# A change to a kernel

A Trainium2 kernel in raw Bass. Each change is traced through the code before it is run; then its result is given, and at the end why.

## The inputs

From the reference program:

~~~python
kernel_name = 'mk_decoder_postln_d1_seqx_r8_0b9aef'
~~~

The reference program's inputs, by name, type and shape:

~~~text
x: float32 [16, 256, 128]
ctx_1024: float32 [16, 1601, 128]
L0_attn_Wr: float32 [128, 128]
L0_attn_Wk: float32 [128, 128]
L0_attn_Wv: float32 [128, 128]
L0_attn_Wo: float32 [128, 128]
L0_attn_decay: float32 [128]
L0_attn_ln_w: float32 [128]
L0_xattn_Wq: float32 [128, 1024]
L0_xattn_bq: float32 [1024]
L0_xattn_Wk: float32 [128, 1024]
L0_xattn_bk: float32 [1024]
L0_xattn_Wv: float32 [128, 1024]
L0_xattn_bv: float32 [1024]
L0_xattn_Wo: float32 [1024, 128]
L0_xattn_bo: float32 [128]
L0_ffn_Wr: float32 [128, 8]
L0_ffn_W1: float32 [8, 128, 512]
L0_ffn_W2: float32 [8, 512, 128]
~~~

## The kernel

This version passes the check below. Parts that the changes do not touch are left out, as marked.

~~~python
from contextlib import ExitStack
import concourse.bass as bass
from concourse import mybir
# ... lines 4 to 9 stand in the diff
AX = mybir.AxisListType
HELD = 1
class Chain:
    def __init__(self, eng, sem):
        self.eng, self.sem, self.base, self.steps = eng, sem, 0, 0
# ... lines 15 to 25 left out
SLOTS_A_BATCH = 8
V_FILLS = 7
# ... lines 28 to 33 stand in the diff
    return f"rows{key[-1]}" if key[0] in ("s", "mx") else "all"
def value_fills(s):
    group = s // 2 + 1
    return [("v", group, n) for n in (range(V_FIRST, V_FILLS) if s % 2 else range(V_FIRST))]
def batch_fills(kind):
    more = kind != "last"
    fills = []
    put = lambda owner, *key: fills.append((key, owner))
    def maximum(r, unit, h):
        put("dve", "mx", r, *unit, h)
    if kind == "start":
# ... lines 45 to 54 left out
        for c in range(4):
            put("dve", "k", 1, c)
        put("dve", "q", 1)
# ... lines 58 to 64 stand in the diff
        return fills
    for s in range(SLOTS_A_BATCH):
        following, after = s < 7 or more, s < 6 or more
        for i, unit in enumerate(MAX_UNITS):
# ... lines 69 to 95 left out
def owned(kind, upto=None):
# ... lines 97 to 100 left out
class Batch:
    def __init__(self, kind, b, batches):
        self.kind, self.b = kind, b
# ... lines 104 to 106 left out
        before = phases[kind]
        self.before = before[-1] if before else None
        self.start = {of: sum(owned(k)[of] for k in before) for of in owned("start")}
    def n(self, a_pair, s, c):
        return self.b * (SLOTS_A_BATCH * a_pair) + (s * a_pair + c)
# ... lines 112 to 122 left out
    def full(self, *key):
        return self._count(maker(key), *self.find(*key))
    def freed(self, *key):
        own, place = self.find(*key)
        owner = FILLS[self._kind(own)][place][1]
        return owner, self._count(owner, own, place)
    def bank(self, *key):
        return RING[(self._count("all fills", *self.find(*key)) - 1) % len(RING)]
# ... lines 131 to 136 left out
def wait(eng, sem, count):
    if not isinstance(count, int) or count > 0:
        eng.wait_ge(sem, count)
def decoder_layer(nc, x, ctx, Wr, Wk, Wv, Wo, decay, ln_w, xWq, xbq, xWk, xbk, xWv, xbv, xWo, xbo,
                  fWr, fW1, fW2, out):
    B, T, D = x.shape
    KEYS = ctx.shape[1]
    AD = xWq.shape[1]
    DH = 64
    H = AD // DH
    NJ = H // 2
    QT = T // P
    KT = -(-KEYS // P)
    KREM = KEYS - (KT - 1) * P
    NT = B * QT
    E = fWr.shape[1]
    F = fW1.shape[2]
    FC = F // P
    CAP = max(-(-B * T // E), 1)
    ST = CAP // P
    SLOTS = E * CAP
    AB = B // 2
    ATILES = 2 * QT
    AN = 2 * T
    SCALE = DH ** -0.5
# ... lines 162 to 165 left out
    WID = [CH, CH, CH, CH + 2]
    KPAD = KEYS + 1
# ... lines 168 to 173 stand in the diff
    xe_dram = nc.dram_tensor("slots_in", [SLOTS, RW], F32, kind="Internal").ap()
    shift_dram = nc.dram_tensor("row_shifts", [2, 2 * QT, P], F32, kind="Internal").ap()
    with ExitStack() as stack:
        def sb(name, shape, dt=F32):
            return stack.enter_context(nc.sbuf_tensor(name, shape, dt))
        def sem(name):
            return stack.enter_context(nc.semaphore(name))
        ps = stack.enter_context(nc.psum_tensor("ps", [P, 8, 512], F32))
        ident = sb("ident", [P, P])
        ones = sb("ones", [P, P])
        tri = sb("tri", [P, P])
# ... lines 185 to 193 stand in the diff
        w_half = sb("w_half", [P, 4])
        w_nhalf = sb("w_nhalf", [P, 4])
        decay_c = sb("decay_c", [P, 1])
        dec = sb("dec", [P, 4])
# ... lines 198 to 204 stand in the diff
        wv_lo = sb("wv_lo", [P, AD], F32R)
        wo_rows = sb("wo_rows", [P, NJ, P])
        bq_c = sb("bq_c", [P, NJ])
# ... lines 208 to 216 left out
        x1T_all = sb("x1T_all", [P, B * T])
        prob_T = sb("prob_T", [P, 2, KT, T])
# ... lines 219 to 224 left out
        hrow = sb("hrow", [P, 4, P])
        x1s = sb("x1s", [P, 4, P])
        x1Ts = sb("x1Ts", [P, AN])
        ms = sb("ms", [P, 4])
        rms = sb("rms", [P, 4])
        stats = sb("stats", [P, 4, 6])
        mv = sb("mv", [P, 4, 2])
        ve = sb("ve", [P, 4])
        rstd = sb("rstd", [P, 4])
        pad = sb("pad", [P, 4])
        ctx_raw = sb("ctx_raw", [P, KT, P])
        ctx_hi = sb("ctx_hi", [P, KPAD], F32R)
# ... lines 237 to 242 stand in the diff
        shift = sb("shift", [P, T], F32R)
        mx = sb("mx", [P, QT, 2, 4])
# ... lines 245 to 250 stand in the diff
        heads_raw = sb("heads_raw", [P, T])
        x2_rows = sb("x2_rows", [P, QT, RW])
        stats2 = sb("stats2", [P, QT, 6])
# ... lines 254 to 260 stand in the diff
        dest = sb("dest", [P, NT], I32)
# ... lines 262 to 267 stand in the diff
        at_weights = [decays[:, e * EW:(e + 1) * EW] for e in range(2)]
        at_weights += [region[:, (e - 2) * EW:(e - 1) * EW] for e in range(2, E)]
        w1_sb = [w[:, 0:F] for w in at_weights]
        w2_sb = [w[:, F:EW].rearrange("p (c d) -> p c d", d=P) for w in at_weights]
        XE, XT = E * ST * RW, 2 * CAP
        assert XE + XT + 2 * ST * P <= 2 * KT * 2 * P
        xe = spare[:, 0:XE].rearrange("p (e t n) -> p e t n", e=E, n=RW)
        xeT = spare[:, XE:XE + XT].rearrange("p (s c) -> p s c", s=2)
        y_rows = spare[:, XE + XT:XE + XT + 2 * ST * P].rearrange("p (s t n) -> p s t n", s=2, n=P)
        h_rows = [xs, xres]
        assert ST == 4 and B * T == 2 * FC * CAP
        hT = x1T_all[:, :].rearrange("p (s f c) -> p s f c", s=2, f=FC)
        x2T = x1Ts[:, 0:T]
        out_rows = x1s[:, 0:QT, :]
        OUT = out.rearrange("b t d -> (b t) d")
# ... lines 283 to 286 left out
        masks_ready = sem("masks_ready")
# ... lines 288 to 294 left out
        w_hi = sem("w_hi")
        w_split = sem("w_split")
# ... lines 297 to 314 left out
        a_x1T_kept = sem("a_x1T_kept")
# ... lines 316 to 318 left out
        ctx_in = sem("ctx_in")
# ... lines 320 to 325 stand in the diff
        ring_dve = sem("ring_dve")
# ... lines 327 to 330 left out
        nm_T_ok = sem("nm_T_ok")
# ... lines 332 to 341 stand in the diff
        o_rows = sem("o_rows")
# ... lines 343 to 347 left out
        c_scatter = sem("c_scatter")
# ... lines 349 to 352 left out
        f_y = sem("f_y")
        f_sum = sem("f_sum")
        f_own = sem("f_own")
        g_var = sem("g_var")
        g_pow = sem("g_pow")
        g_ready = sem("g_ready")
        g_out = [sem(f"g_out{i}") for i in range(2)]
# ... lines 360 to 364 left out
        def _(sp):
# ... lines 366 to 429 left out
            sp.dma_start(xe_dram.rearrange("(s p) d -> p s d", p=P),
                         no_row[:, None, :].broadcast_to([P, SLOTS // P, RW])).then_inc(slots_zeroed, 16)
# ... lines 432 to 442 left out
            def load_weights(e):
                sp.dma_start(w1_sb[e], fW1[e]).then_inc(w_in[e], 16)
# ... lines 445 to 451 stand in the diff
            sp.wait_ge(c_scatter, 16 * NT)
            for e in range(E):
                sp.dma_start(xe[:, e, :, :], xe_dram[e * CAP:(e + 1) * CAP].rearrange("(t p) d -> p t d", p=P))\
                    .then_inc(xe_in[e], 16)
            store_dropped(B - 1)
            sp.wait_ge(o_out, 16 * B)
            for i in range(2):
                sp.wait_ge(g_out[i], 16 * ST * (E // 2))
        @block.gpsimd
        def _(pool):
            for held in (a_x1_kept,):
                pool.sem_inc(held, HELD)
            own = Chain(pool, pool_own)
            nc.gpsimd.memset(no_row[:, 0:D + 1], 0.0).then_inc(consts_ready, 1)
            nc.gpsimd.memset(no_row[:, D + 1:RW].bitcast(I32), NO_TOKEN).then_inc(consts_ready, 1)
            own(nc.gpsimd.memset(ident[:, :], 0.0))
            nc.gpsimd.affine_select(out=ident[:, :], in_=ident[:, :], compare_op=ALU.not_equal, fill=1.0,
                                    base=0, pattern=[[-1, P]], channel_multiplier=1).then_inc(masks_ready, 1)
            own(nc.gpsimd.memset(tri[:, :], 0.0))
            nc.gpsimd.affine_select(out=tri[:, :], in_=tri[:, :], compare_op=ALU.is_ge, fill=1.0,
                                    base=0, pattern=[[-1, P]], channel_multiplier=1).then_inc(masks_ready, 1)
            nc.gpsimd.memset(ones[:, :], 1.0).then_inc(masks_ready, 1)
            nc.gpsimd.memset(minus_half[:, :], -0.5).then_inc(masks_ready, 1)
            nc.gpsimd.iota(token_ids[:, :], pattern=[[P, NT]], base=0, channel_multiplier=1).then_inc(masks_ready, 1)
# ... lines 476 to 481 stand in the diff
            with pool.Fori(0, AB) as i:
                power(rms[:, :], ms[:, :], a_var, i * 2 + 1, a_pow)
                power(rstd[:, :], ve[:, :], a_var, i * 2 + 2, a_pow)
                pool.wait_ge(a_x1, i + 1)
                nc.gpsimd.tensor_copy(x_all[:, bass.ds(i * 4, 4), :], x1s[:, :, :]).then_inc(a_x1_kept, 1)
            def sum_keys(at, s):
# ... lines 488 to 494 stand in the diff
                    if k == 1:
                        op = nc.gpsimd.tensor_tensor(acc[:, :, :], prob_T[:, :, 0, :], prob_T[:, :, 1, :], ALU.add)
                    else:
                        pool.wait_ge(key_sum, at.n(12, s, n))
# ... lines 499 to 501 left out
                    op.then_inc(key_sum, 1)
            def finish_norm(b):
                power(rstd[:, 0:QT], ve[:, 0:QT], b_var, b + 1, b_pow)
                pool.wait_ge(b_pow, b + 1)
                wait(pool, c_scatter, 16 * QT * b)
                for qt in range(QT):
                    nc.gpsimd.tensor_scalar(x2_rows[:, qt, 0:D], hrow[:, qt, :], mv[:, qt, 0:1],
# ... lines 509 to 514 stand in the diff
                wait(pool, o_out, 16 * b)
                for qt in range(QT):
                    last = nc.gpsimd.tensor_scalar(out_rows[:, qt, :], x2_rows[:, qt, 0:D], mv2[:, qt, 0:1],
                                                   rstd2[:, qt:qt + 1], ALU.subtract, ALU.mult)
                last.then_inc(o_rows, 1)
            def to_slots(b):
                if b == 0:
                    pool.wait_ge(slots_zeroed, 16)
                pool.wait_ge(x2_rows_ok, b + 1)
                pool.wait_ge(c_dest, b + 1)
                for qt in range(QT):
                    t = b * QT + qt
                    nc.gpsimd.indirect_dma_start(
                        xe_dram[:, :], bass.IndirectOffsetOnAxis(ap=dest[:, t:t + 1], axis=0), x2_rows[:, qt, :], None,
                        bounds_check=SLOTS - 1, oob_is_err=False).then_inc(c_scatter, 16)
            pool.wait_ge(a_x1T_kept, AB + HELD)
# ... lines 531 to 539 left out
                            to_slots(at.b - 1)
            batch(Batch("first", 0, B))
# ... lines 542 to 560 stand in the diff
                act.sem_inc(held, HELD)
            copy = nc.scalar.copy
# ... lines 563 to 568 stand in the diff
            copy(w_T[:, 0:3, :], ps[:, 0, 0:3 * P].rearrange("p (m n) -> p m n", m=3)).then_inc(setup_ev_act, 1)
            def tokens(i):
                act.wait_ge(a_xT_ps, i + 1 + HELD)
                copy(xT[:, :], ps[:, 0, :]).then_inc(a_xT, 1)
            def keys(i):
                act.wait_ge(a_rkv, i * 3 + 2)
                copy(ksb[:, :], ps[:, 2, :]).then_inc(a_gate, 1)
            def gate(i):
                act.wait_ge(a_rkv, i * 3 + 1)
                nc.scalar.activation(th[:, :], ps[:, 1, :], ACT.Tanh, scale=0.5).then_inc(a_gate, 1)
            def squares(i):
                act.wait_ge(a_y, i + 1)
                act.wait_ge(a_o, i * 2 + HELD)
# ... lines 582 to 601 left out
            keep_x1T(AB - 1)
            def context_high(at, r, n_batches, c):
                tiles = K_CHUNKS[c]
# ... lines 605 to 610 stand in the diff
                                     ACT.Identity, bias=bk_c[:, r % NJ:r % NJ + 1]).then_inc(kh_ok, 1)
            def queries_high(at, r):
                act.wait_ge(ring_full, at.full("q", r))
                nc.scalar.activation(q_hi[r % 2][:, :], ps[:, at.bank("q", r), 0:T], ACT.Identity,
                                     bias=bq_s[:, r % NJ:r % NJ + 1]).then_inc(qh_ok, 1)
            def values_out(at, g, n):
                act.wait_ge(ring_full, at.full("v", g, n))
                if n == 0 and at.kind != "start":
                    if at.kind != "first" or g > 1:
                        act.wait_ge(ring_full, at.full("pv", 2 * g - 3))
                src = ps[:, at.bank("v", g, n), :].rearrange("p (k n) -> p k n", n=2 * P)
                if n < V_FILLS - 1:
                    copy(v_sb[:, g % 2, 2 * n:2 * n + 2, :], src).then_inc(ring_act, 1)
                else:
                    copy(v_sb[0:KREM, g % 2, KT - 1, :], src[0:KREM, 0, :]).then_inc(ring_act, 1)
# ... lines 626 to 655 left out
            def batch(at):
                more = at.kind != "last"
                for s in range(NJ):
                    following, after = s < NJ - 1 or more, s < NJ - 2 or more
                    before = s > 0 or at.kind != "first"
# ... lines 661 to 670 left out
                    if after:
                        queries_high(at, s + 2)
# ... lines 673 to 678 stand in the diff
                        logits_exp(at.b - 1)
                    if before:
                        sums_out(at, s - 1)
                    if following:
# ... lines 683 to 688 stand in the diff
                keys_high(at, 0, c)
            queries_high(at, 0)
# ... lines 691 to 718 left out
        def _(dve):
# ... lines 720 to 751 left out
            own(v.reciprocal(scale_t[:, :, :], inv_scale[:, :, :]))
            own(v.tensor_copy(inv_scale[:, :, :], scale_t[:, :, :]))
# ... lines 754 to 763 stand in the diff
            v.tensor_tensor(bo_all[:, :], ps[:, 6, 0:P], bo_b[:, :], ALU.add).then_inc(tables_dve, 1)
            dve.wait_ge(tables_dve, 1)
            def carry_wait(n=0):
                v.memset(pad[:, n:n + 1], 0.0)
            def moments(tiles):
# ... lines 769 to 771 left out
                carry_wait()
# ... lines 773 to 829 left out
            def context_low(at, r, b, c):
                tiles = K_CHUNKS[c]
                k0, n = tiles[0] * P, sum(P if k < KT - 1 else KREM + 1 for k in tiles)
# ... lines 833 to 838 stand in the diff
                v.scalar_tensor_tensor(k_lo[r % 2][:, cols], ps[:, at.bank("k", r, c), 0:WID[c]],
                                       bk_c[:, r % NJ:r % NJ + 1], k_hi[r % 2][:, cols].bitcast(F32),
                                       ALU.add, ALU.subtract).then_inc(ring_dve, 1)
            def queries_low(at, r):
                dve.wait_ge(qh_ok, at.n(1, r, 1))
                v.scalar_tensor_tensor(q_lo[r % 2][:, :], ps[:, at.bank("q", r), 0:T], bq_s[:, r % NJ:r % NJ + 1],
                                       q_hi[r % 2][:, :].bitcast(F32), ALU.add, ALU.subtract).then_inc(ring_dve, 1)
            def maxima(at, r, units):
                wait(dve, nm_ok, at.n(2, r, 0))
                for c, qt in units:
                    for h in (1, 0):
                        dve.wait_ge(rows_full[h], at.full("mx", r, c, qt, h))
                        v.tensor_reduce(mx[:, qt, h, c:c + 1], ps[:, at.bank("mx", r, c, qt, h), 0:WID[c]],
                                        AX.X, ALU.max).then_inc(ring_dve, 1)
            def row_shift(at, r, qt):
                _, count = at.freed("mx", r, 3, qt, 0)
                dve.wait_ge(ring_dve, count)
                if qt == 0 and at.kind != "start" and (at.kind != "first" or r > 0):
                    dve.wait_ge(shift_sent, at.n(64, r, 0))
                v.tensor_reduce(nm[:, qt:2 * QT:QT], mx[:, qt, :, :], AX.X, ALU.max, negate=True).then_inc(nm_ok, 1)
# ... lines 859 to 864 stand in the diff
                v.reciprocal(rden[:, :], den[:, :]).then_inc(rden_ok, 1)
            def normalise(at, r):
                dve.wait_ge(rden_ok, at.n(1, r, 1))
                _, count = at.freed("pv", r)
                dve.wait_ge(ring_act, count)
                if r == 0 and at.kind != "first":
                    dve.wait_ge(ring_full, at.full("out", -1))
                v.tensor_tensor(heads_T[:, r % NJ, :], heads_raw[:, :], rden[:, :], ALU.mult).then_inc(norm_ok, 1)
            def finish_rows(at, b):
                dve.wait_ge(a_x1_kept, AB + HELD)
                wait(dve, x2_rows_ok, b)
# ... lines 876 to 885 stand in the diff
                last.then_inc(y_own, 1)
                dve.wait_ge(y_own, b * 4 + 2)
                carry_wait()
                for t in range(QT):
                    last = v.bn_aggr(mv[:, t, :], stats[:, t, :])
                last.then_inc(y_own, 1)
                dve.wait_ge(y_own, b * 4 + 3)
# ... lines 893 to 898 stand in the diff
                for t in range(QT):
                    last = v.bn_stats(stats2[:, t, :], x2_rows[:, t, 0:D])
                route(last)
                carry_wait(2)
# ... lines 903 to 905 left out
                v.tensor_scalar(ve2[:, :], mv2[:, :, 1], 1e-5, None, ALU.add).then_inc(o_var, 1)
            over = lambda a: a[:, :, None].broadcast_to([P, QT, E])
            def choose(at, b):
                dve.wait_ge(ring_full, at.full("logits", -1))
                logits = ps[:, at.bank("logits", -1), 0:QT * E].rearrange("p (t e) -> p t e", e=E)
                route(v.tensor_reduce(top[:, :], logits, AX.X, ALU.max))
                wait(dve, c_exp, b)
                route(v.tensor_tensor(lm[:, :, :], logits, over(top), ALU.subtract))
                v.tensor_scalar(rk[:, :, :], lm[:, :, :], 0.0, None, ALU.is_ge).then_inc(ring_dve, 1)
                _, count = at.freed("logits", -1)
# ... lines 916 to 921 left out
            def place(at, b):
# ... lines 923 to 931 left out
                _, count = at.freed("ranks", -1)
# ... lines 933 to 941 left out
            def batch(at):
                more = at.kind != "last"
                for s in range(NJ):
# ... lines 945 to 952 left out
                            row_shift(at, s + 1, 1)
# ... lines 954 to 959 stand in the diff
                        finish_rows(at, at.b - 1)
# ... lines 961 to 966 stand in the diff
                        if s == 4:
# ... lines 968 to 970 left out
            route = Chain(dve, r_own)
# ... lines 972 to 977 stand in the diff
                keys_low(at, 0, c)
# ... lines 979 to 989 left out
            at = Batch("end", B, B)
# ... lines 991 to 1002 stand in the diff
                    last = v.scalar_tensor_tensor(h[:, t, :], ps[:, 6 + e % 2, t * P:t * P + P], xe[:, e, t, D:D + 1],
                                                  xe[:, e, t, 0:D], ALU.mult, ALU.add)
# ... lines 1005 to 1009 left out
                carry_wait()
# ... lines 1011 to 1013 left out
                v.tensor_scalar(ve[:, :], mv[:, :, 1], 1e-5, None, ALU.add).then_inc(g_var, 1)
                dve.wait_ge(g_pow, e + 1)
                if e >= 2:
                    dve.wait_ge(g_out[e % 2], 16 * ST * (e // 2))
                for t in range(ST):
                    last = v.tensor_scalar(y_rows[:, e % 2, t, :], h[:, t, :], mv[:, t, 0:1], rstd[:, t:t + 1],
# ... lines 1020 to 1032 stand in the diff
            last.then_inc(setup_tr, 1)
            pe.wait_ge(weights_in, 16 * 6)
            for j in range(NJ):
# ... lines 1036 to 1083 left out
            def banks_of(at, *keys, also=()):
                products = [at.find(*key) for key in also]
                products += [at.held_by(*key) for key in keys
                             if at.kind != "start" or PLACE["start"][key] >= len(RING)]
                for owner, emptied in (("act", ring_act), ("dve", ring_dve)):
                    count = at.emptied(owner, products)
                    if count is not None:
                        pe.wait_ge(emptied, count)
                return [at.bank(*key) for key in keys]
            def bank_of(at, *key):
                return banks_of(at, key)[0]
            def context(at, r, b, c):
# ... lines 1096 to 1101 left out
                last.then_inc(ring_full, 1)
            def context_read(at, r):
                _, count = at.freed("ctx", r, 3)
                pe.wait_ge(ring_dve, count)
            def keys(at, r, c):
                bank, j = bank_of(at, "k", r, c), r % NJ
                o, cols = ps[:, bank, 0:WID[c]], slice(KEY0[c], KEY0[c] + WID[c])
                mm(o, wk_hi[:, j * P:j * P + P], ctx_hi[:, cols], start=True, stop=False)
                mm(o, wk_hi[:, j * P:j * P + P], ctx_lo[:, cols], start=False, stop=False)
                mm(o, wk_lo[:, j * P:j * P + P], ctx_hi[:, cols], start=False, stop=True).then_inc(ring_full, 1)
# ... lines 1112 to 1119 stand in the diff
                for i, k in enumerate(tiles):
                    rows = P if k < KT - 1 else KREM
                    o, cols = ps[0:rows, bank, i * 2 * P:(i + 1) * 2 * P], slice(k * P, k * P + rows)
# ... lines 1123 to 1125 left out
                last.then_inc(ring_full, 1)
# ... lines 1127 to 1131 left out
            def score_step(s, h, bank, n, k, step):
                rows = P if k < KT - 1 else KREM
                lanes, cols = slice(h * DH, h * DH + DH), slice(k * P, k * P + rows)
# ... lines 1135 to 1139 left out
            def score_unit(at, s, i, unit):
                tiles = [2 * i - 2, 2 * i - 1] if i else [KT - 1]
# ... lines 1142 to 1157 left out
            def attend(at, r):
                bank, = banks_of(at, ("pv", r), also=[("s", r, UNITS - 1, 1)])
                v0 = r % NJ % 2 * P
                for k in range(KT):
                    rows = P if k < KT - 1 else KREM
                    for h in range(2):
                        last = mm(ps[h * DH:h * DH + DH, bank, 0:T],
                                  v_sb[0:rows, r % NJ // 2 % 2, k, v0 + h * DH:v0 + h * DH + DH],
# ... lines 1166 to 1177 stand in the diff
                for qt in range(QT):
                    for j in range(NJ):
                        last = mm(ps[:, bank, qt * P:qt * P + P], heads_T[:, j, qt * P:qt * P + P], wo_rows[:, j, :],
                                  start=(j == 0), stop=(j == NJ - 1))
                last.then_inc(ring_full, 1)
            def turn_x2(at, b):
                pe.wait_ge(x2_rows_ok, b + 1)
# ... lines 1185 to 1187 left out
                last.then_inc(ring_full, 1)
            def route_logits(at):
# ... lines 1190 to 1193 left out
                last.then_inc(ring_full, 1)
            def ranks(at, b):
                pe.wait_ge(c_hot, b + 1)
                bank = bank_of(at, "ranks", -1)
# ... lines 1198 to 1206 stand in the diff
                for s in range(NJ):
                    following, after = s < NJ - 1 or more, s < NJ - 2 or more
                    for i, unit in enumerate(MAX_UNITS):
# ... lines 1210 to 1254 left out
            batch(Batch("first", 0, B))
            for b in range(1, B - 1):
# ... lines 1257 to 1264 stand in the diff
            def turn_slots(e):
                pe.wait_ge(xe_in[e], 16)
# ... lines 1267 to 1279 left out
            def down(e):
                if e >= 2:
                    pe.wait_ge(f_sum, e - 1)
                pe.wait_ge(f_relu, e * FC + FC)
                for t in range(ST):
# ... lines 1285 to 1291 stand in the diff
                up(e)
                if e < E - 1:
# ... lines 1294 to 1298 left out
def kernel(**inputs):
# ... lines 1300 to 1305 left out
    for name in _INS:
        a = _np.ascontiguousarray(inputs[name])
        arrays[f"in_{name}_dram"] = a
        args.append(nc.dram_tensor(f"in_{name}_dram", a.shape, _mybir.dt.from_np(a.dtype), kind="ExternalInput").ap())
    shape = inputs["x"].shape
    args.append(nc.dram_tensor("out_0_dram", shape, _mybir.dt.float32, kind="ExternalOutput").ap())
# ... lines 1312 to 1314 left out
~~~

## The check

Each version is built for the chip and then run in the instruction-level simulator with its race detector on. The run must end, and the outputs must be finite and agree with the reference within bounds. A version can fail by a data race, a semaphore race, a deadlock, NaN or inf, wrong values, a read of memory that it has not written, or a refusal by the build. The simulator fills memory that was never written with NaN and refuses most reads of bytes that still belong to an earlier tile.

## Change 1, to the kernel above

~~~diff
--- before.py
+++ after.py
@@ -4,6 +4,7 @@
 P = 128
 F32 = mybir.dt.float32
 F32R = mybir.dt.float32r
+BF16 = mybir.dt.bfloat16
 I32 = mybir.dt.int32
 ALU = mybir.AluOpType
 ACT = mybir.ActivationFunctionType
@@ -28,6 +29,7 @@
 V_FIRST = 4
 MAX_UNITS = ((0, 0), (0, 1), (1, 0), (1, 1), (2, 0), (2, 1), (3, 0), (3, 1))
 ROUTE_PAIRS = {1: ("dve", "out"), 3: ("act", "x2t"), 4: ("dve", "logits"), 6: ("dve", "ranks")}
+LATE_TILE = 6
 UNITS = 7
 MAKERS = ("rows0", "rows1", "all")
 def maker(key):
@@ -58,7 +60,8 @@
         return fills
     if kind == "end":
         put("act", "den", -1)
-        put("dve", "out", -1)
+        for qt in range(2):
+            put("dve", "out", -1, qt)
         put("act", "x2t", -1)
         put("dve", "logits", -1)
         put("dve", "ranks", -1)
@@ -168,6 +171,8 @@
     assert KT == 2 * (UNITS - 1) + 1 and NJ == SLOTS_A_BATCH
     K_CHUNKS = [list(range(4 * c, min(4 * c + 4, KT))) for c in range(4)]
     NPAIRS = B * NJ
+    SUMS = (NPAIRS - 1) * 12 + LATE_TILE
+    LATE_SUMS = KT - 1 - LATE_TILE - 1
     SPREAD = 1.0 / DH
     RW = D + 2
     NO_TOKEN = B * T
@@ -185,9 +190,6 @@
         iota8 = sb("iota8", [P, QT, E])
         token_ids = sb("token_ids", [P, NT], I32)
         minus_half = sb("minus_half", [P, 4])
-        w_rows = sb("w_rows", [P, 4, P])
-        w_tmp = sb("w_tmp", [P, 4, P])
-        w_tern = sb("w_tern", [P, 4, P])
         w_T = sb("w_T", [P, 4, P])
         w_sum = sb("w_sum", [P, 4])
         w_scale = sb("w_scale", [P, 4])
@@ -198,7 +200,8 @@
         lnw_c = sb("lnw_c", [P, 1])
         tables = sb("tables", [P, 4, 2, T])
         scale_t, inv_scale, half_scale, carry = (tables[:, n, :, :] for n in range(4))
-        wq_s = sb("wq_s", [P, AD])
+        wq_hi = sb("wq_hi", [P, AD], F32R)
+        wq_lo = sb("wq_lo", [P, AD], F32R)
         wk_hi = sb("wk_hi", [P, AD], F32R)
         wk_lo = sb("wk_lo", [P, AD], F32R)
         wv_hi = sb("wv_hi", [P, AD], F32R)
@@ -237,6 +240,8 @@
         ctx_lo = sb("ctx_lo", [P, KPAD], F32R)
         k_hi = [sb(f"k_hi{i}", [P, KPAD], F32R) for i in range(2)]
         k_lo = [sb(f"k_lo{i}", [P, KPAD], F32R) for i in range(2)]
+        x1_hi = sb("x1_hi", [P, T], F32R)
+        x1_lo = sb("x1_lo", [P, T], F32R)
         q_hi = [sb(f"q_hi{i}", [P, T], F32R) for i in range(2)]
         q_lo = [sb(f"q_lo{i}", [P, T], F32R) for i in range(2)]
         v_sb = sb("v_sb", [P, 2, KT, 2 * P])
@@ -245,6 +250,7 @@
         nm = sb("nm", [P, 32])
         nm_T = sb("nm_T", [P, 32])
         shift_f = sb("shift_f", [P, T])
+        late_sums = x1Ts[:, :].rearrange("p (h t) -> p h t", h=2)
         key_sums = [sb(f"key_sums{i}", [P, 2, T]) for i in range(2)]
         den = sb("den", [P, T])
         rden = sb("rden", [P, T])
@@ -254,7 +260,10 @@
         mv2 = sb("mv2", [P, QT, 2])
         ve2 = sb("ve2", [P, QT])
         rstd2 = sb("rstd2", [P, QT])
-        lm, ex, cand, hot, rk = (sb(name, [P, QT, E]) for name in ("lm", "ex", "cand", "hot", "rk"))
+        lm, ex, cand, rk = (sb(name, [P, QT, E]) for name in ("lm", "ex", "cand", "rk"))
+        hot = sb("hot", [P, QT, E], BF16)
+        ones_b = sb("ones_b", [P, P], BF16)
+        tri_b = sb("tri_b", [P, P], BF16)
         filled = sb("filled", [P, E])
         top, vmin, tden, rank, keep, slot = (sb(name, [P, QT]) for name in
                                              ("top", "vmin", "tden", "rank", "keep", "slot"))
@@ -262,6 +271,8 @@
         heads_T = sb("heads_T", [P, NJ, T])
         spare = v_sb[:, :, :, :].rearrange("p g k n -> p (g k n)")
         wq_rows, wk_rows, wv_rows = (spare[:, n * AD:(n + 1) * AD] for n in range(3))
+        w_rows, w_tmp, w_tern = (spare[:, 3 * AD + n * 4 * P:3 * AD + (n + 1) * 4 * P].rearrange("p (m n) -> p m n", n=P)
+                                 for n in range(3))
         EW = F + FC * P
         assert 2 * EW == 4 * 2 * T and (E - 2) * EW <= 2 * KT * T
         decays = tables[:, :, :, :].rearrange("p n b t -> p (n b t)")
@@ -320,6 +331,8 @@
         ctx_hi_ok = sem("ctx_hi_ok")
         kh_ok = sem("kh_ok")
         qh_ok = sem("qh_ok")
+        x1_hi_ok = sem("x1_hi_ok")
+        x1_lo_ok = sem("x1_lo_ok")
         ring_full = sem("ring_full")
         rows_full = [sem(f"rows_full{h}") for h in range(2)]
         ring_act = sem("ring_act")
@@ -332,10 +345,12 @@
         rden_ok = sem("rden_ok")
         norm_ok = sem("norm_ok")
         key_sum = sem("key_sum")
+        late_sum = sem("late_sum")
         y_own = sem("y_own")
         b_var = sem("b_var")
         b_pow = sem("b_pow")
         x2_rows_ok = sem("x2_rows_ok")
+        ids_ok = sem("ids_ok")
         r_own = sem("r_own")
         o_var = sem("o_var")
         o_pow = sem("o_pow")
@@ -445,7 +460,8 @@
                 sp.dma_start(w2_sb[e], fW2[e].rearrange("(c p) d -> p c d", p=P)).then_inc(w_in[e], 16)
             load_weights(0)
             load_weights(1)
-            sp.wait_ge(key_sum, at.n(12, NJ - 1, 12))
+            sp.wait_ge(key_sum, SUMS)
+            sp.wait_ge(late_sum, LATE_SUMS)
             sp.wait_ge(ring_full, at.full("pv", NJ - 1))
             for e in range(2, E):
                 load_weights(e)
@@ -476,6 +492,8 @@
             nc.gpsimd.iota(iota8[:, :, :], pattern=[[0, QT], [1, E]], base=0, channel_multiplier=0,
                            allow_small_or_imprecise_dtypes=True).then_inc(masks_ready, 1)
             pool.wait_ge(masks_ready, 6)
+            nc.gpsimd.tensor_copy(tri_b[:, :], tri[:, :]).then_inc(masks_ready, 1)
+            nc.gpsimd.tensor_copy(ones_b[:, :], ones[:, :]).then_inc(masks_ready, 1)
             def power(dst, src, ready, count, done):
                 pool.wait_ge(ready, count)
                 nc.gpsimd.tensor_tensor(dst, src, minus_half[:, 0:src.shape[-1]], ALU.pow).then_inc(done, 1)
@@ -488,7 +506,8 @@
                 acc = key_sums[s % 2]
                 if at.kind != "first" or s >= 2:
                     wait(pool, ring_full, at.full("den", s - 2))
-                for n, k in enumerate([1, KT - 1] + list(range(2, KT - 1))):
+                tiles = [1, KT - 1] + list(range(2, KT - 1 if at.kind != "last" or s < NJ - 1 else LATE_TILE))
+                for n, k in enumerate(tiles):
                     if k % 2 == 0 or k == 1:
                         _, count = at.freed("s", s, max(1, (k // 2 + 1) % UNITS), 1)
                         pool.wait_ge(ring_act, count)
@@ -509,6 +528,12 @@
                                             rstd[:, qt:qt + 1], ALU.subtract, ALU.mult)
                 nc.gpsimd.tensor_copy(x2_rows[:, :, D + 1:RW].rearrange("p t a -> p (t a)").bitcast(I32),
                                       token_ids[:, b * QT:(b + 1) * QT]).then_inc(x2_rows_ok, 1)
+            def last_norm(b):
+                pool.wait_ge(c_scatter, 16 * QT * b)
+                nc.gpsimd.tensor_copy(x2_rows[:, :, D + 1:RW].rearrange("p t a -> p (t a)").bitcast(I32),
+                                      token_ids[:, b * QT:(b + 1) * QT]).then_inc(ids_ok, 1)
+                power(rstd[:, 0:QT], ve[:, 0:QT], b_var, b + 1, b_pow)
+                pool.wait_ge(ids_ok, 1)
             def dropped_rows(b):
                 power(rstd2[:, :], ve2[:, :], o_var, b + 1, o_pow)
                 pool.wait_ge(o_pow, b + 1)
@@ -542,19 +567,27 @@
             for b in range(1, B - 1):
                 batch(Batch("mid", b, B))
             batch(Batch("last", B - 1, B))
-            finish_norm(B - 1)
+            last_norm(B - 1)
             to_slots(B - 1)
             dropped_rows(B - 1)
             pool.wait_ge(o_out, 16 * B)
             power(rstd[:, :], ve[:, :], g_var, 1, g_pow)
-            for e in range(E):
+            def to_tokens(e, t):
+                nc.gpsimd.indirect_dma_start(
+                    OUT, bass.IndirectOffsetOnAxis(ap=xe[:, e, t, D + 1:RW].bitcast(I32), axis=0),
+                    y_rows[:, e % 2, t, :], None, bounds_check=B * T - 1, oob_is_err=False).then_inc(g_out[e % 2], 16)
+            for e in range(E - 1):
                 pool.wait_ge(g_ready, e + 1)
                 for t in range(ST):
-                    nc.gpsimd.indirect_dma_start(
-                        OUT, bass.IndirectOffsetOnAxis(ap=xe[:, e, t, D + 1:RW].bitcast(I32), axis=0),
-                        y_rows[:, e % 2, t, :], None, bounds_check=B * T - 1, oob_is_err=False).then_inc(g_out[e % 2], 16)
-                if e < E - 1:
+                    to_tokens(e, t)
+                if e < E - 2:
                     power(rstd[:, :], ve[:, :], g_var, e + 2, g_pow)
+            for t in range(ST + 1):
+                if t < ST:
+                    power(rstd[:, t:t + 1], ve[:, t:t + 1], g_var, E + t, g_pow)
+                if t > 0:
+                    pool.wait_ge(g_ready, E - 1 + t)
+                    to_tokens(E - 1, t - 1)
         @block.scalar
         def _(act):
             for held in (a_x1T_kept,):
@@ -563,6 +596,7 @@
             act.wait_ge(tern_in, 16 * 6)
             nc.scalar.activation(dec[:, 0:1], decay_c[:, :], ACT.Exp, scale=-1.0).then_inc(decay_exp, 1)
             act.wait_ge(qk_in, 16 * 3)
+            nc.scalar.activation(wq_hi[:, :], wq_rows, ACT.Copy, scale=SCALE).then_inc(w_hi, 1)
             copy(wk_hi[:, :], wk_rows).then_inc(w_hi, 1)
             copy(wv_hi[:, :], wv_rows).then_inc(w_hi, 1)
             act.wait_ge(setup_tr, 1)
@@ -605,6 +639,8 @@
                 n = sum(P if k < KT - 1 else KREM + 1 for k in tiles)
                 act.wait_ge(ring_full, at.full("ctx", r, c))
                 copy(ctx_hi[:, tiles[0] * P:tiles[0] * P + n], ps[:, at.bank("ctx", r, c), 0:n]).then_inc(ctx_hi_ok, 1)
+            def tokens_high(b):
+                copy(x1_hi[:, :], x1T_all[:, b * T:(b + 1) * T]).then_inc(x1_hi_ok, 1)
             def keys_high(at, r, c):
                 act.wait_ge(ring_full, at.full("k", r, c))
                 nc.scalar.activation(k_hi[r % 2][:, KEY0[c]:KEY0[c] + WID[c]], ps[:, at.bank("k", r, c), 0:WID[c]],
@@ -673,6 +709,7 @@
                     if s == 3 and at.kind != "first":
                         x2_turned(at)
                     if s == 5 and more:
+                        tokens_high(at.b + 1)
                         for c in range(4):
                             context_high(at, NJ, at.b + 1, c)
                     if s == 5 and at.kind != "first":
@@ -683,6 +720,8 @@
                         shift_out(at, s + 1)
             at = Batch("start", 0, B)
             act.wait_ge(w_split, 4)
+            act.wait_ge(a_x1T_kept, AB + HELD)
+            tokens_high(0)
             for c in range(4):
                 context_high(at, 0, 0, c)
             for c in range(4):
@@ -754,10 +793,11 @@
             own(v.memset(carry[:, :, 1:T], 1.0))
             dve.wait_ge(weights_in, 16 * 6)
             dve.wait_ge(qk_in, 16 * 3)
-            v.tensor_scalar(wq_s[:, :], wq_rows, SCALE, None, ALU.mult).then_inc(w_split, 1)
             v.memset(shift_w[:, :].bitcast(F32), SPREAD)
             v.tensor_scalar(bq_s[:, :], bq_c[:, :], SCALE, None, ALU.mult).then_inc(w_split, 1)
-            dve.wait_ge(w_hi, 2)
+            dve.wait_ge(w_hi, 3)
+            v.scalar_tensor_tensor(wq_lo[:, :], wq_rows, SCALE, wq_hi[:, :].bitcast(F32), ALU.mult, ALU.subtract)\
+                .then_inc(w_split, 1)
             v.tensor_tensor(wk_lo[:, :], wk_rows, wk_hi[:, :].bitcast(F32), ALU.subtract).then_inc(w_split, 1)
             v.tensor_tensor(wv_lo[:, :], wv_rows, wv_hi[:, :].bitcast(F32), ALU.subtract).then_inc(w_split, 1)
             dve.wait_ge(setup_mm, 1)
@@ -833,6 +873,10 @@
                 dve.wait_ge(ctx_hi_ok, b * 4 + c + 1)
                 v.tensor_tensor(ctx_lo[:, k0:k0 + n], ps[:, at.bank("ctx", r, c), 0:n],
                                 ctx_hi[:, k0:k0 + n].bitcast(F32), ALU.subtract).then_inc(ring_dve, 1)
+            def tokens_low(b):
+                dve.wait_ge(x1_hi_ok, b + 1)
+                v.tensor_tensor(x1_lo[:, :], x1T_all[:, b * T:(b + 1) * T], x1_hi[:, :].bitcast(F32), ALU.subtract)\
+                    .then_inc(x1_lo_ok, 1)
             def keys_low(at, r, c):
                 dve.wait_ge(kh_ok, at.n(4, r, c + 1))
                 cols = slice(KEY0[c], KEY0[c] + WID[c])
@@ -859,6 +903,18 @@
                 if qt == 1:
                     dve.wait_ge(nm_ok, at.n(2, r, 2))
                     v.transpose(nm_T[:, :], nm[:, :]).then_inc(nm_T_ok, 1)
+            def sum_late_keys(at):
+                s = NJ - 1
+                for n, k in enumerate(range(LATE_TILE + 1, KT - 1)):
+                    if k % 2 == 0 or n == 0:
+                        _, count = at.freed("s", s, k // 2 + 1, 1)
+                        dve.wait_ge(ring_act, count)
+                    if n == 0:
+                        op = v.tensor_tensor(late_sums, prob_T[:, :, k - 1, :], prob_T[:, :, k, :], ALU.add)
+                    else:
+                        dve.wait_ge(late_sum, n)
+                        op = v.tensor_tensor(late_sums, late_sums, prob_T[:, :, k, :], ALU.add)
+                    op.then_inc(late_sum, 1)
             def reciprocals(at, r):
                 _, count = at.freed("den", r)
                 dve.wait_ge(ring_act, count)
@@ -876,10 +932,18 @@
                 v.tensor_tensor(hrow[:, 0:QT, :], x_all[:, bass.ds(b * QT, QT), :],
                                 bo_all[:, None, :].broadcast_to([P, QT, P]), ALU.add).then_inc(y_own, 1)
                 dve.wait_ge(y_own, b * 4 + 1)
-                dve.wait_ge(ring_full, at.full("out", -1))
-                v.tensor_tensor(hrow[:, 0:QT, :], ps[:, at.bank("out", -1), 0:QT * P].rearrange("p (t n) -> p t n", n=P),
-                                hrow[:, 0:QT, :], ALU.add).then_inc(ring_dve, 1)
-                _, count = at.freed("out", -1)
+                if at.kind == "end":
+                    for qt in range(QT):
+                        dve.wait_ge(ring_full, at.full("out", -1, qt))
+                        v.tensor_tensor(hrow[:, qt, :], ps[:, at.bank("out", -1, qt), 0:P], hrow[:, qt, :], ALU.add)\
+                            .then_inc(ring_dve, 1)
+                    _, count = at.freed("out", -1, QT - 1)
+                else:
+                    dve.wait_ge(ring_full, at.full("out", -1))
+                    v.tensor_tensor(hrow[:, 0:QT, :],
+                                    ps[:, at.bank("out", -1), 0:QT * P].rearrange("p (t n) -> p t n", n=P),
+                                    hrow[:, 0:QT, :], ALU.add).then_inc(ring_dve, 1)
+                    _, count = at.freed("out", -1)
                 dve.wait_ge(ring_dve, count)
                 for t in range(QT):
                     last = v.bn_stats(stats[:, t, :], hrow[:, t, :])
@@ -893,6 +957,13 @@
                 v.tensor_scalar(ve[:, 0:QT], mv[:, 0:QT, 1], 1e-5, None, ALU.add).then_inc(y_own, 1)
                 dve.wait_ge(y_own, b * 4 + 4)
                 v.memset(pad[:, 1:2], 0.0).then_inc(b_var, 1)
+            def x2_norm(b):
+                dve.wait_ge(b_pow, b + 1)
+                wait(dve, c_scatter, 16 * QT * b)
+                for qt in range(QT):
+                    last = v.tensor_scalar(x2_rows[:, qt, 0:D], hrow[:, qt, :], mv[:, qt, 0:1], rstd[:, qt:qt + 1],
+                                           ALU.subtract, ALU.mult)
+                last.then_inc(x2_rows_ok, 1)
             def dropped_moments(b):
                 dve.wait_ge(x2_rows_ok, b + 1)
                 wait(dve, o_rows, b)
@@ -954,6 +1025,7 @@
                     if after:
                         queries_low(at, s + 2)
                     if s == 5 and more:
+                        tokens_low(at.b + 1)
                         for c in range(4):
                             context_low(at, NJ, at.b + 1, c)
                     if s == 1 and at.kind != "first":
@@ -961,6 +1033,8 @@
                     if s > 0 or at.kind != "first":
                         reciprocals(at, s - 1)
                         normalise(at, s - 1)
+                    if s == NJ - 1 and not more:
+                        sum_late_keys(at)
                     if at.kind != "first":
                         if s == 2:
                             dropped_moments(at.b - 1)
@@ -972,6 +1046,8 @@
             route(v.memset(filled[:, :], 0.0))
             own(v.memset(nm[:, :], 0.0))
             at = Batch("start", 0, B)
+            dve.wait_ge(a_x1T_kept, AB + HELD)
+            tokens_low(0)
             for c in range(4):
                 context_low(at, 0, 0, c)
             for c in range(4):
@@ -991,12 +1067,13 @@
             reciprocals(at, -1)
             normalise(at, -1)
             finish_rows(at, B - 1)
+            x2_norm(B - 1)
             choose(at, B - 1)
             place(at, B - 1)
             dropped_moments(B - 1)
             dve.wait_ge(o_rows, B)
             expert = Chain(dve, f_own)
-            for e in range(E):
+            for e in range(E - 1):
                 h = h_rows[e % 2]
                 dve.wait_ge(f_y, e + 1)
                 for t in range(ST):
@@ -1020,13 +1097,32 @@
                                            ALU.subtract, ALU.mult)
                 last.then_inc(g_ready, 1)
                 dve.wait_ge(g_ready, e + 1)
+            e, h = E - 1, h_rows[(E - 1) % 2]
+            def tile_sum(t):
+                dve.wait_ge(f_y, E + t)
+                expert(v.scalar_tensor_tensor(h[:, t, :], ps[:, 6 + e % 2, t * P:t * P + P], xe[:, e, t, D:D + 1],
+                                              xe[:, e, t, 0:D], ALU.mult, ALU.add))
+                expert(v.bn_stats(stats[:, t, :], h[:, t, :]))
+                carry_wait()
+                expert(v.bn_aggr(mv[:, t, :], stats[:, t, :]))
+                v.tensor_scalar(ve[:, t:t + 1], mv[:, t, 1:2], 1e-5, None, ALU.add).then_inc(g_var, 1)
+            def tile_norm(t):
+                dve.wait_ge(g_pow, E + t)
+                v.tensor_scalar(y_rows[:, e % 2, t, :], h[:, t, :], mv[:, t, 0:1], rstd[:, t:t + 1],
+                                ALU.subtract, ALU.mult).then_inc(g_ready, 1)
+            dve.wait_ge(g_out[e % 2], 16 * ST * (e // 2))
+            for t in range(ST):
+                tile_sum(t)
+                if t > 0:
+                    tile_norm(t - 1)
+            tile_norm(ST - 1)
         @block.tensor
         def _(pe):
             for held in (a_x1T_ps, a_xT_ps, a_o,):
                 pe.sem_inc(held, HELD)
             mm = nc.tensor.matmul
             tr = nc.tensor.transpose
-            pe.wait_ge(masks_ready, 6)
+            pe.wait_ge(masks_ready, 8)
             pe.wait_ge(tern_ready, 4)
             for m in range(4):
                 last = tr(ps[:, 0, m * P:m * P + P], w_tern[:, m, :], ident[:, :])
@@ -1112,8 +1208,12 @@
             def queries(at, r):
                 bank, j = bank_of(at, "q", r), r % NJ
                 b = at.b + r // NJ
-                mm(ps[:, bank, 0:T], wq_s[:, j * P:j * P + P], x1T_all[:, bass.ds(b * T, T)], start=True, stop=True)\
-                    .then_inc(ring_full, 1)
+                o, cols = ps[:, bank, 0:T], slice(j * P, j * P + P)
+                if j == 0:
+                    pe.wait_ge(x1_lo_ok, b + 1)
+                mm(o, wq_hi[:, cols], x1_hi[:, :], start=True, stop=False)
+                mm(o, wq_hi[:, cols], x1_lo[:, :], start=False, stop=False)
+                mm(o, wq_lo[:, cols], x1_hi[:, :], start=False, stop=True).then_inc(ring_full, 1)
             def values(at, g, n):
                 bank, g0 = bank_of(at, "v", g, n), g % 4 * 2 * P
                 tiles = (2 * n, 2 * n + 1) if n < V_FILLS - 1 else (KT - 1,)
@@ -1166,12 +1266,31 @@
                                   prob_T[0:rows, h, k, :], start=(k == 0), stop=(k == KT - 1))
                 last.then_inc(ring_full, 1)
             def denominators(at, r):
-                pe.wait_ge(key_sum, at.n(12, r, 12))
+                sums = [key_sums[r % 2]]
+                if at.kind == "end":
+                    pe.wait_ge(key_sum, SUMS)
+                    pe.wait_ge(late_sum, LATE_SUMS)
+                    sums.append(late_sums)
+                else:
+                    pe.wait_ge(key_sum, at.n(12, r, 12))
                 bank = bank_of(at, "den", r)
-                for h in range(2):
-                    last = mm(ps[h * DH:h * DH + DH, bank, 0:T], ones[:, 0:DH], key_sums[r % 2][:, h, :],
-                              start=True, stop=True)
+                for i, part in enumerate(sums):
+                    for h in range(2):
+                        last = mm(ps[h * DH:h * DH + DH, bank, 0:T], ones[:, 0:DH], part[:, h, :],
+                                  start=(i == 0), stop=(i == len(sums) - 1))
                 last.then_inc(ring_full, 1)
+            def project_early(at):
+                pe.wait_ge(norm_ok, at.n(1, 0, -1))
+                banks = banks_of(at, *[("out", -1, qt) for qt in range(QT)])
+                for qt in range(QT):
+                    for j in range(NJ - 1):
+                        mm(ps[:, banks[qt], 0:P], heads_T[:, j, qt * P:qt * P + P], wo_rows[:, j, :],
+                           start=(j == 0), stop=False)
+            def project_late(at):
+                pe.wait_ge(norm_ok, at.n(1, 0, 0))
+                for qt in range(QT):
+                    mm(ps[:, at.bank("out", -1, qt), 0:P], heads_T[:, NJ - 1, qt * P:qt * P + P], wo_rows[:, NJ - 1, :],
+                       start=False, stop=True).then_inc(ring_full, 1)
             def project(at):
                 pe.wait_ge(norm_ok, at.n(1, 0, 0))
                 bank = bank_of(at, "out", -1)
@@ -1198,9 +1317,9 @@
                 o = lambda t: ps[:, bank, t * E:t * E + E]
                 for t in range(QT + 1):
                     for before in range(t):
-                        last = mm(o(t), ones[:, :], hot[:, before, :], start=(before == 0), stop=(t == QT and before == QT - 1))
+                        last = mm(o(t), ones_b[:, :], hot[:, before, :], start=(before == 0), stop=(t == QT and before == QT - 1))
                     if t < QT:
-                        last = mm(o(t), tri[:, :], hot[:, t, :], start=(t == 0), stop=True)
+                        last = mm(o(t), tri_b[:, :], hot[:, t, :], start=(t == 0), stop=True)
                 last.then_inc(ring_full, 1)
             def batch(at):
                 more = at.kind != "last"
@@ -1257,8 +1376,9 @@
                 batch(Batch("mid", b, B))
             batch(Batch("last", B - 1, B))
             at = Batch("end", B, B)
+            project_early(at)
             denominators(at, -1)
-            project(at)
+            project_late(at)
             turn_x2(at, B - 1)
             route_logits(at)
             ranks(at, B - 1)
@@ -1285,7 +1405,8 @@
                     for f in range(FC):
                         last = mm(ps[:, 6 + e % 2, t * P:t * P + P], hT[:, e % 2, f, t * P:t * P + P],
                                   w2_sb[e][:, f, :], start=(f == 0), stop=(f == FC - 1))
-                last.then_inc(f_y, 1)
+                    if e == E - 1 or t == ST - 1:
+                        last.then_inc(f_y, 1)
             pe.wait_ge(c_dest, B)
             turn_slots(0)
             for e in range(E):
~~~

### Trace

1. Hunks in order.
 - Constants: BF16, LATE_TILE=6, SUMS, LATE_SUMS. The "end" fills split `out` into `("out", -1, qt)`.
 - SBUF: `w_rows/w_tmp/w_tern` move into `spare` (`v_sb`). `wq_s` becomes `wq_hi/wq_lo`. `x1_hi/x1_lo`, `ones_b/tri_b` and a bf16 `hot` are added. `late_sums` aliases `x1Ts`.
 - Semaphores: `x1_hi_ok`, `x1_lo_ok`, `late_sum`, `ids_ok`.
 - SP: the weight loads wait on SUMS and LATE_SUMS.
 - Pool: bf16 masks, shorter `sum_keys`, `last_norm`, last expert by tile.
 - ACT: scaled copy to `wq_hi`, `tokens_high`.
 - DVE: `wq_lo`, `tokens_low`, `sum_late_keys`, per-tile `out` add, `x2_norm`, `tile_sum`/`tile_norm`.
 - PE: mask wait of 8, three-term queries, two-part denominators, `project_early`/`project_late`, bf16 ranks, `f_y` per tile for the last expert.

2. Sizes. `AN = 2 * T` and `x1s` holds 4 rows with `out_rows = x1s[:, 0:QT, :]`; ATILES = 2·QT = 4 gives QT=2, T=256. NJ=8, KT=13, AD=1024. `spare` has 2·13·256 = 6656 columns; the new views end at 3072+1536 = 4608. SBUF growth is 8+2+0.5 KiB against 6+4 KiB removed, about +0.5 KiB less the `hot` saving. No total can be formed.

3. Can `v_sb` be written while `w_tern` is still read? ACT, the writer in `values_out`, has already passed `act.wait_ge(setup_tr, 1)`, which follows PE's transposes, and `act.wait_ge(w_split, 4)`. `w_rows` and `w_tmp` feed `w_tern` before `tern_ready`. These waits close it.

4. `w_split`: the increments are now bq_s, wq_lo, wk_lo, wv_lo, still 4. `w_hi` gets 3 and DVE waits for 3. `wq_lo` is wq·SCALE − wq_hi, with matching scale in ACT's Copy. Operands are SBUF with partitions from 0.

5. Does `tokens_high(b+1)` at s=5 overwrite `x1_hi` while batch b's queries read it? ACT first runs `queries_high(at, 7)`, which waits `ring_full` for q 7, the last query of batch b. DVE's `queries_low(at, 7)` waits `qh_ok`, so `x1_lo` is covered too. PE's r=8 has j=0 and waits `x1_lo_ok` ≥ at.b+2, given by `tokens_low(at.b+1)`. At start the wait is 1, given by `tokens_low(0)`. No cycle: q 7 does not depend on the next tokens.

6. Key sums for the last pair: Pool tiles are [1, 12, 2, 3, 4, 5], six increments, so SUMS = (NPAIRS−1)·12+6. DVE runs k=7..11, five increments, LATE_SUMS = 13−1−6−1 = 5. Tiles 0..5 and 12 plus 6..11 cover all 13. The waits use units 4, 5, 6, whose tiles are (6,7), (8,9), (10,11). Counts agree.

7. Is `x1Ts` still in use as `x2T` when `late_sums` is written? In the last batch the route logits read `x2T`, and DVE's `choose` waits `ring_full` for "logits" before s=7, provided its call sits at the s=4 branch (the call line is left out). The end's `x2T` write follows `turn_x2`, which waits `x2_rows_ok`, after `normalise(at, -1)` and thus after the denominators were read out. The printed waits order it.

8. Denominators: i=0 starts, i=1 stops, on partitions 0–63 and 64–127. The Trainium skill's page "PSUM — Partial Sum Buffer" states that a starting matmul clears bits only for its bank and the quadrants it writes, so the two halves do not disturb one another.

9. `project_early`: `norm_ok` ≥ 8B−1 covers heads 0..6; `project_late` waits 8B. The two token tiles have separate fills and so adjacent ring slots. `ring_full` order is den, out 0, out 1, matching the fill order. The helpers `find` and `held_by` are left out; other three-part keys such as `("k", r, c)` already use them.

10. `x2_norm`: it overwrites `x2_rows` that Pool's `dropped_rows(B-2)` read. Pool issues `last_norm`'s `power` after those reads, and `b_pow` B follows it. `c_scatter` covers the previous scatter. `x2_rows_ok` changes incrementer, but DVE first waits `x2_rows_ok` ≥ b in `finish_rows`, so the increments are ordered. `to_slots` has `ids_ok` on its own queue.

11. Bf16 `hot`, `ones_b`, `tri_b`: 0/1 values are exact and both matmul operands are bf16. `masks_ready` reaches 8 from Pool's two copies, and PE waits 8.

12. Pool tail, taking E as 8 for counting: full powers use `g_var` 1..7. The last expert gives `g_var` 8..11; `g_pow` after tile t is 8+t, equal to `tile_norm`'s E+t. `g_ready` for tile t−1 is 7+t, equal to Pool's wait. `g_out[1]` waits 16·4·3, met by experts 1, 3, 5. `f_y`: seven increments, then 8, 9, 10, 11, equal to E+t. Semaphore values fit, with no deadlock here.

13. Which PSUM banks does that tail touch? `down(E-1)` writes `ps[:, 6 + e % 2, t * P:t * P + P]`. With e odd this is bank 7 for every t: columns 0–127, 128–255, 256–383, 384–511, all 128 partitions. Formerly `f_y` rose once, after t=3. Now `if e == E - 1 or t == ST - 1:` raises it after t=0, and PE goes straight on to t=1 in bank 7; the printed loop from `for t` to the increment has no wait on DVE.

14. Meanwhile DVE passes `dve.wait_ge(f_y, E + t)` at t=0 and issues `expert(v.scalar_tensor_tensor(h[:, t, :], ps[:, 6 + e % 2, t * P:t * P + P], ...))`, a read of bank 7, columns 0–127, all four quadrants. Could disjoint columns make it safe? The same PSUM page says a TensorE write and a VectorE read in one bank and quadrant at once raise a collision even on disjoint columns, with no arbitration. Could timing separate them? PE's next FC matmuls are already ready (`f_relu` e·FC+FC was waited before the loop), so they run as the increment reaches DVE. Nothing orders the pair. The same recurs at t=1 and t=2.

15. Does `project_late` have the same problem? No: out 0 and out 1 are in different banks, so DVE reading out 0 while PE finishes out 1 is legal. Experts 0..E−2 still signal after t=3, and e, e+1 alternate banks 6 and 7.

16. Weighing: the sole fault found is the last expert's unordered PE writes and DVE reads of bank 7. It occurs late, but on every schedule the pair is unordered. Sums should stay numerically right in a model without banks, so a pass remains possible if only byte overlap is examined. The forecast is a data race in the form of a PSUM bank conflict.

Verdict before the run: it fails with a data race (chance of passing: 35 in 100).

### Result

The version failed with a data race.

~~~text
PsumBankConflict: PSUM bank conflict (core 0): DVE READ(ps) and the earlier PE WRITE(ps) both use PSUM bank 7, partitions 0-31, and nothing orders them: the earlier instruction is PE instruction #24324 and engine DVE is only synchronized with PE instructions through #24314.
Prior Instruction I-53135 :  PE Matmult out=[dt.float32@ps_set+3968:[[4096, 128], [1, 128]]] in=[dt.float32@prob_T_set+5760:[[6656, 128], [1, 128]], dt.float32@x1T_all_set+2944:[[4096, 128], [1, 128]]] start_tensor_calc=False stop_tensor_calc=False tile_size=(128, 128) tile_position=(0, 0) 
Current Instruction I-22858 : DVE TensorScalarPtr wait:S[f_y]>=8 out=[dt.float32@xres_set:[[512, 128], [1, 128]]] in=[dt.float32@ps_set+3584:[[4096, 128], [1, 128]], dt.float32@v_sb_set+3768:[[6656, 128], [1, 1]], dt.float32@v_sb_set+3640:[[6656, 128], [1, 128]]] op0=AluOpType.mult reverse0=False op1=AluOpType.add reverse1=False apply_transpose=False is_tensor_scalar_addr=False is_scalar_tensor_tensor=True is_tensor_tensor_scan=False negate_second_output=False  update:S[f_own]++1
~~~

## Trying a fix

Steps 13 and 14 found this. Offset 3584 is tile 0 of bank 7, read by DVE after `f_y` 8; offset 3968 is tile 3, f=1, the tenth matmul after #24314, hence #24324. Separate banks per last-expert tile remove the conflict and keep the overlap.

~~~diff
--- before.py
+++ after.py
@@ -1101,5 +1101,5 @@
             def tile_sum(t):
                 dve.wait_ge(f_y, E + t)
-                expert(v.scalar_tensor_tensor(h[:, t, :], ps[:, 6 + e % 2, t * P:t * P + P], xe[:, e, t, D:D + 1],
+                expert(v.scalar_tensor_tensor(h[:, t, :], ps[:, t, t * P:t * P + P], xe[:, e, t, D:D + 1],
                                               xe[:, e, t, 0:D], ALU.mult, ALU.add))
                 expert(v.bn_stats(stats[:, t, :], h[:, t, :]))
@@ -1404,5 +1404,5 @@
                 for t in range(ST):
                     for f in range(FC):
-                        last = mm(ps[:, 6 + e % 2, t * P:t * P + P], hT[:, e % 2, f, t * P:t * P + P],
+                        last = mm(ps[:, t if e == E - 1 else 6 + e % 2, t * P:t * P + P], hT[:, e % 2, f, t * P:t * P + P],
                                   w2_sb[e][:, f, :], start=(f == 0), stop=(f == FC - 1))
                     if e == E - 1 or t == ST - 1:
~~~

Tiles 0 to 3 of the last expert now use banks 0 to 3, so DVE never reads the bank PE writes next. Those banks likely held `up` or `turn_slots` products; the wait `f_relu` e·FC+FC should show them all read. No semaphore count or SBUF size changes. The risk is an unprinted reader of banks 0 to 3, or a later fault in the tail that this conflict hid. Chance of passing: 87 in 100.

The patched version passed the check.

The run confirms the cure: the patched version passed in the simulator and was not run on a chip. Tile t's product and DVE's read of it now lie in bank t; no wait was added, so the overlap and the per-tile signal stay. The lines that fill and read banks 0 to 3 for `up` and `turn_slots` are left out, so the try guessed that `f_relu` at e·FC+FC shows them free; the pass agrees with the guess. Hunks that no run tested alone are not proven.

## Why change 1 failed

The rule that decides is in the Trainium skill's page "PSUM — Partial Sum Buffer": two engines in one bank and quadrant at once collide, even at disjoint columns. Before the change `f_y` rose once per expert, after t=3, so DVE read the bank only when all of the expert's matmuls were done. By that page an overlap on a chip raises error 1004, and colliding reads mostly return wrong data (not run).

The trace in hindsight. The forecast was right. Steps 13 and 14 decided it: the early `f_y`, the shared bank 7, and the rule that disjoint columns do not help. Step 12 took E as 8 only for counting; the message's wait for `f_y` at 8 in tile 0's read confirms it. Steps 3, 7, 9 and 15 lean partly on left-out lines: the producers of `w_tern`, where `choose` is called, `find` and `held_by`, and RING's contents. The patched version keeps all those places and changes only the last expert's banks, so the simulator finds no further fault there; for the chip that settles nothing.

To carry over. When a change signals a reader per tile instead of once per group, check whether the remaining tiles are still being written by TensorE into the same PSUM bank and quadrants; disjoint columns do not separate the two engines.
